# A change to a kernel

A Trainium2 kernel in Tile for eight cores. Each change is traced through the code before it is run; then its result is given, and at the end why.

## The inputs

From the reference program:

~~~python
kernel_name = 'mk_hybrid_d1_jaxref_r8_ecb210'
~~~

The reference program's inputs, by name, type and shape, before any split over the cores:

~~~text
L0_attn_a_x: bfloat16 [4, 1024, 128]
L0_attn_a_Wk: bfloat16 [128, 128]
L0_attn_a_Wq: bfloat16 [128, 128]
L0_attn_a_Wv: bfloat16 [128, 128]
L0_attn_a_Wo: bfloat16 [128, 128]
L0_attn_a_bo: bfloat16 [128]
L0_attn_a_kln_w: bfloat16 [8]
L0_attn_a_kln_b: bfloat16 [8]
L0_attn_a_qln_w: bfloat16 [8]
L0_attn_a_qln_b: bfloat16 [8]
L0_attn_b_ternary_factor_u: bfloat16 [1024, 128]
L0_attn_b_ternary_factor_v: bfloat16 [1024, 128]
L0_ffn_ln1_g: bfloat16 [128]
L0_ffn_ln1_b: bfloat16 [128]
L0_ffn_attn_w: bfloat16 [128, 128]
L0_ffn_ln2_g: bfloat16 [128]
L0_ffn_ln2_b: bfloat16 [128]
L0_ffn_gate_w: bfloat16 [8, 128]
L0_ffn_gate_proj: bfloat16 [8, 512, 128]
L0_ffn_up_proj: bfloat16 [8, 512, 128]
L0_ffn_down_proj: bfloat16 [8, 128, 512]
~~~

## The kernel

This version passes the check below. Parts that the changes do not touch are left out, as marked.

~~~python
from functools import partial as F_
from itertools import chain
import ml_dtypes
import numpy as np
import concourse.tile as tile
from concourse import bass, mybir
from concourse.kernels.custom_comms.operand import DstId, remote_transfer
from concourse.libnrt import (
    PhysicalAddress,
    get_dma_mask_from_physical,
    logical_to_physical_core_id,
)
F32 = mybir.dt.float32
BF = mybir.dt.bfloat16
HF = mybir.dt.float16
AF = mybir.ActivationFunctionType
ALU = mybir.AluOpType
AX = mybir.AxisListType
ET = mybir.EngineType
EPS = 1e-5
GROUPS = [list(range(8))]
SAFE = 75.0
def input_shard_spec():
    return {
        "L0_attn_a_x": (("core_a", "core_b"), None, None),
        "L0_attn_b_ternary_factor_u": ("hbm", None),
        "L0_attn_b_ternary_factor_v": ("hbm", None),
    }
# ... lines 29 to 46 left out
def kernel(tc, ins, outs):
    nc = tc.nc
    out = outs[0][:]
    W = {k[3:]: v[:] for k, v in ins.items()}
    x = W["attn_a_x"]
    pid = nc.partition_id()
    par = pid % 2
    cst, id32 = _consts()
    V, S, G, PE = nc.vector, nc.scalar, nc.gpsimd, nc.tensor
    from contextlib import ExitStack
    with ExitStack() as st:
        con = st.enter_context(tc.tile_pool(name="con", bufs=1))
        psF = st.enter_context(tc.tile_pool(name="psF", bufs=2, space=bass.MemoryType.PSUM))
        psV = st.enter_context(tc.tile_pool(name="psV", bufs=4, space=bass.MemoryType.PSUM))
        sm = st.enter_context(tc.tile_pool(name="sm", bufs=2))
        pd = st.enter_context(tc.tile_pool(name="pd", bufs=2, space=bass.MemoryType.DRAM))
        pstk = ExitStack()
        pf1 = pstk.enter_context(tc.tile_pool(name="pf", bufs=2))
        rst = ExitStack()
        raw = rst.enter_context(tc.tile_pool(name="raw", bufs=1))
        def vps(shape, dt=F32, nm="v"):
            return psV.tile(shape, dt, name=nm, tag="v")
        def fps(nm="f"):
            return psF.tile([128, 2, 512], F32, name=nm, tag="f")
        S.preload_act_table_set("natural_log_exp_and_others")
        xall = raw.tile([128, 8, 128], BF, name="xall")
        nc.sync.dma_start(out=xall[:, 0:4], in_=x[0, 0:512].rearrange("(n p) e -> p n e", p=128))
        nc.scalar.dma_start(out=xall[:, 4:8], in_=x[0, 512:1024].rearrange("(n p) e -> p n e", p=128))
        epst = con.tile([128, 1], F32, name="epst")
        mhalf = con.tile([128, 16], F32, name="mhalf")
        V.memset(epst[:], EPS)
        V.memset(mhalf[:], -0.5)
        LD = nc.sync.dma_start
        ident = con.tile([128, 128], BF, name="ident")
        LD(out=ident[:], in_=nc.inline_tensor(cst["ident"], name="c_ident")[:])
        identh = con.tile([128, 128], HF, name="identh")
        V.tensor_copy(out=identh[:], in_=ident[:])
        wqk = raw.tile([128, 2, 128], BF, name="wqk")
        LD(out=wqk[:, 1], in_=W["attn_a_Wk"])
        LD(out=wqk[:, 0], in_=W["attn_a_Wq"])
        hblk = raw.tile([128, 128], BF, name="hblk")
        LD(out=hblk[:], in_=nc.inline_tensor(cst["hblk"], name="c_hblk")[:])
        wv = raw.tile([128, 128], BF, name="wv")
        LD(out=wv[:], in_=W["attn_a_Wv"])
        hmask = raw.tile([128, 24], BF, name="hmask")
        LD(out=hmask[:], in_=nc.inline_tensor(cst["hmask"], name="c_hmask")[:])
        prm = raw.tile([128, 4, 8], BF, name="prm")
        for i, nm in enumerate(("qln_w", "qln_b", "kln_w", "kln_b")):
            LD(out=prm[:, i], in_=W["attn_a_" + nm].unsqueeze(0).broadcast_to([128, 8]))
        qkp = raw.tile([128, 4], F32, name="qkp")
        causal2 = raw.tile([128, 2, 64], BF, name="causal2")
        LD(out=causal2[:], in_=nc.inline_tensor(cst["causal"], name="c_causal")[:].rearrange("o p f -> p o f"))
        causal = raw.tile([128, 2, 32], BF, name="causal")
# ... lines 100 to 103 left out
        aw = raw.tile([128, 128], BF, name="aw")
        LD(out=aw[:], in_=W["ffn_attn_w"])
        gw = raw.tile([8, 128], BF, name="gw")
        LD(out=gw[:], in_=W["ffn_gate_w"])
        wgn = raw.tile([128, 32, 128], BF, name="wgn")
        wun = raw.tile([128, 32, 128], BF, name="wun")
        wdn = raw.tile([128, 8, 512], BF, name="wdn")
        lnp = con.tile([128, 4], BF, name="lnp")
        wo = raw.tile([128, 128], BF, name="wo")
        bo = raw.tile([128, 128], BF, name="bo")
        id32t = con.tile([128, 128], F32, name="id32t")
        xq = raw.tile([128, 2, 2, 128], BF, name="xq")
        xqv = x[0].rearrange("(m q p b) e -> p q m b e", m=2, q=128, p=2, b=2)
        for hf in range(2):
# ... lines 118 to 122 left out
            if hf == 0:
# ... lines 124 to 126 left out
                for i, nm in enumerate(("ln1_g", "ln1_b", "ln2_g", "ln2_b")):
                    LD(out=lnp[:, i : i + 1], in_=W["ffn_" + nm].unsqueeze(1))
                LD(
                    out=xq[:].rearrange("q m b e -> q m (b e)"),
                    in_=xqv[bass.ds(par, 1)].rearrange("o q m b e -> (o q) m (b e)"),
                )
        fu, fv = W["attn_b_ternary_factor_u"], W["attn_b_ternary_factor_v"]
        fun = con.tile([128, 4, 128], BF, name="fun")
        fvn = con.tile([128, 4, 128], BF, name="fvn")
        LD(out=fun[:], in_=fu.rearrange("(n p) e -> p n e", p=128))
        LD(out=fvn[:], in_=fv.rearrange("(n p) e -> p n e", p=128))
        lnp32 = con.tile([128, 4], F32, name="lnp32")
        xo = con.tile([128, 2, 2, 256], HF, name="xo")
        xr = [con.tile([128, 256], HF, name=f"xr{m}") for m in range(2)]
        gr = [con.tile([128, 256], HF, name=f"gr{m}") for m in range(2)]
        gs = [con.tile([128, 256], HF, name=f"gs{m}") for m in range(2)]
        orv = [con.tile([128, 8, 256], BF, name=f"orv{m}") for m in range(2)]
        omine = [con.tile([128, 256], BF, name=f"omine{m}") for m in range(2)]
        wgT = con.tile([128, 32, 128], HF, name="wgT")
        wuT = con.tile([128, 32, 128], HF, name="wuT")
        wdT = con.tile([128, 32, 128], HF, name="wdT")
        awT = con.tile([128, 128], HF, name="awT")
        gwT = con.tile([128, 8], F32, name="gwT")
        fuT = con.tile([128, 4, 128], HF, name="fuT")
        fvT = con.tile([128, 4, 128], HF, name="fvT")
        def prep_weights():
            tp = vps([128, 1024], BF)
            PE.transpose(tp[:, 0:128], aw[:], ident[:])
            PE.transpose(tp[:, 128:136], gw[:], ident[0:8, 0:8])
            V.tensor_copy(out=awT[:], in_=tp[:, 0:128])
            V.tensor_copy(out=gwT[:], in_=tp[:, 128:136])
            V.tensor_copy(out=lnp32[:], in_=lnp[:])
            yield
            wdnv = wdn[:].rearrange("h e (c i) -> h (e c) i", c=4)
            for o in range(4):
                for src, dst in ((wgn, wgT), (wun, wuT), (wdnv, wdT)):
                    tp = vps([128, 8, 128], BF)
                    for i in range(8):
                        PE.transpose(tp[:, i], src[:, 8 * o + i], ident[:])
                    V.tensor_copy(out=dst[:, 8 * o : 8 * o + 8], in_=tp[:])
                    yield
            tp = vps([128, 8, 128], BF)
            for i in range(4):
                PE.transpose(tp[:, i], fun[:, i], ident[:])
                PE.transpose(tp[:, 4 + i], fvn[:, i], ident[:])
            V.tensor_copy(out=fuT[:], in_=tp[:, 0:4])
            V.tensor_copy(out=fvT[:], in_=tp[:, 4:8])
            yield
        def bn(xt, nb, nm):
            s6 = sm.tile([128, nb, 6], F32, name="s6" + nm)
            mv = sm.tile([128, nb, 2], F32, name="mv" + nm)
            for i in range(nb):
                V.bn_stats(out=s6[:, i], in_=xt[:, i])
                V.bn_aggr(out=mv[:, i], in_=s6[:, i])
            return mv
        x1 = con.tile([128, 4, 128], F32, name="x1")
        x2 = con.tile([128, 4, 128], F32, name="x2")
        A = {}
        SC = float(1.0 / np.sqrt(8.0))
        def attn_setup(pa):
            wm = sm.tile([128, 32], F32, name="wm")
            V.tensor_reduce(
                out=wm[:], in_=wqk[:].rearrange("p a (h s) -> p (a h) s", s=8), axis=AX.X, op=ALU.add
            )
            A["wqkc"] = pa.tile([128, 2, 128], HF, name="wqkc")
            V.scalar_tensor_tensor(
                out=A["wqkc"][:].rearrange("p a (h s) -> p (a h) s", s=8),
                in0=wm[:].unsqueeze(2).broadcast_to([128, 32, 8]), scalar=-0.125,
                in1=wqk[:].rearrange("p a (h s) -> p (a h) s", s=8), op0=ALU.mult, op1=ALU.add,
            )
            pm = sm.tile([128, 4, 8], F32, name="pm")
            V.tensor_tensor(
                out=pm[:], in0=prm[:], in1=hmask[:, 16:24].unsqueeze(1).broadcast_to([128, 4, 8]), op=ALU.mult
            )
            V.tensor_reduce(out=qkp[:], in_=pm[:], axis=AX.X, op=ALU.add)
            A["wqm"] = sm.tile([128, 2, 16], F32, name="wqm")
            for a in range(2):
                V.tensor_tensor(
                    out=A["wqm"][:, a], in0=hmask[:, 0:16], in1=qkp[:, a : a + 1].broadcast_to([128, 16]), op=ALU.mult
                )
            A["kT"] = pa.tile([128, 1024], HF, name="kT")
            A["qm"] = pa.tile([128, 16, 2, 256], HF, name="qm")
            A["va"] = pa.tile([128, 8, 16, 9], BF, name="va")
            V.memset(A["va"][:, :, :, 8:9], 1.0)
            A["xb"] = pa.tile([128, 4, 128], F32, name="xb")
        def guard(pa):
            s2 = sm.tile([128, 4, 8], F32, name="g_s2")
            V.tensor_tensor(out=s2[:], in0=prm[:], in1=prm[:], op=ALU.mult)
            t = sm.tile([128, 4], F32, name="g_t")
            V.tensor_reduce(out=t[:, 0:2], in_=s2[:, 0:4:2], axis=AX.X, op=ALU.max)
            V.tensor_reduce(out=t[:, 2:4], in_=s2[:, 1:4:2], axis=AX.X, op=ALU.add)
            V.tensor_scalar(out=t[:, 0:2], in0=t[:, 0:2], scalar1=8.0, scalar2=None, op0=ALU.mult)
            half = sm.tile([128, 4], F32, name="g_half")
            V.memset(half[:], 0.5)
            G.tensor_tensor(out=t[:], in0=t[:], in1=half[:], op=ALU.pow)
            V.tensor_tensor(out=t[:, 0:2], in0=t[:, 0:2], in1=t[:, 2:4], op=ALU.add)
            V.tensor_tensor(out=t[:, 2:3], in0=t[:, 0:1], in1=t[:, 1:2], op=ALU.mult)
            V.tensor_scalar(
                out=t[:, 3:4], in0=t[:, 2:3], scalar1=SAFE * float(np.sqrt(8.0)), scalar2=None, op0=ALU.is_le
            )
            A["flag"] = pa.tile([128, 1], mybir.dt.int32, name="flag")
            V.tensor_scalar(out=A["flag"][:], in0=t[:, 3:4], scalar1=0.0, scalar2=None, op0=ALU.is_equal)
            A["x1s"] = pa.tile([128, 4, 128], F32, name="x1s")
            V.memset(A["x1s"][:], 0.0)
        def attn_true_max(pa):
            kT, qm, va = A["kT"], A["qm"], A["va"]
            mk = pa.tile([128, 2, 512], BF, name="mk_n")
            nc.sync.dma_start(
                out=mk[:].rearrange("p b k -> p (b k)"),
                in_=nc.inline_tensor(cst["cneg"], name="c_cneg")[:][bass.ds(par, 1)].rearrange("o p f -> p (o f)"),
            )
            ss = pa.tile([128, 1024], F32, name="ss")
            Ps = pa.tile([128, 1024], BF, name="Ps")
            PT = pa.tile([128, 8, 128], BF, name="PT")
            mx = pa.tile([128, 2], F32, name="mx")
            os_ = pa.tile([128, 128], HF, name="os")
            osT = pa.tile([128, 128], HF, name="osT")
            for m in range(2):
                nk = 512 * (m + 1)
                for b in range(2):
                    with tc.For_i(0, 16) as h:
                        sp = fps("sp")
                        for a in range(m + 1):
                            PE.matmul(
                                sp[:, a], lhsT=qm[:, bass.ds(h, 1), m, 128 * b : 128 * b + 128].rearrange("p o q -> p (o q)"),
                                rhs=kT[:, 512 * a : 512 * a + 512], start=True, stop=True,
                            )
                        V.tensor_tensor(out=ss[:, 512 * m : nk], in0=sp[:, m], in1=mk[:, b], op=ALU.add)
                        if m:
                            V.tensor_copy(out=ss[:, 0:512], in_=sp[:, 0])
                        V.tensor_reduce(out=mx[:, 0:1], in_=ss[:, 0:nk], axis=AX.X, op=ALU.max)
                        V.tensor_scalar(out=mx[:, 0:1], in0=mx[:, 0:1], scalar1=-SC, scalar2=None, op0=ALU.mult)
                        S.activation(Ps[:, 0:nk], ss[:, 0:nk], AF.Exp, scale=SC, bias=mx[:, 0:1])
                        tp = vps([128, 8, 128], BF)
                        for kb in range(nk // 128):
                            PE.transpose(tp[:, kb], Ps[:, 128 * kb : 128 * kb + 128], ident[:])
                        V.tensor_copy(out=PT[:, 0 : nk // 128], in_=tp[:, 0 : nk // 128])
                        av = vps([128, 9])
                        for kb in range(nk // 128):
                            PE.matmul(
                                av[:], lhsT=PT[:, kb], rhs=va[:, kb, bass.ds(h, 1)].rearrange("p o s -> p (o s)"),
                                start=(kb == 0), stop=(kb == nk // 128 - 1),
                            )
                        V.reciprocal(out=mx[:, 1:2], in_=av[:, 8:9])
                        V.tensor_scalar(
                            out=os_[:, bass.ds(h * 8, 8)], in0=av[:, 0:8], scalar1=mx[:, 1:2], scalar2=None, op0=ALU.mult
                        )
                    tp = vps([128, 128], HF)
                    PE.transpose(tp[:], os_[:], identh[:])
                    V.tensor_copy(out=osT[:], in_=tp[:])
                    po = vps([128, 128])
                    PE.matmul(po[:], lhsT=osT[:], rhs=wo[:], start=True, stop=True)
                    V.tensor_tensor(out=A["x1s"][:, 2 * m + b], in0=po[:], in1=A["xb"][:, 2 * m + b], op=ALU.add)
            V.memset(qm[:], 0.0)
        def attn_pro(pa, m):
            xm = xall[:, 4 * m : 4 * m + 4]
            mv = bn(xm, 4, "0")
            rs = sm.tile([128, 4], F32, name="rs0")
            S.activation(rs[:], mv[:, :, 1], AF.Ln, bias=epst[:])
            S.activation(rs[:], rs[:], AF.Exp, scale=-0.5)
            if m == 0:
                attn_setup(pa)
            yield
            xn = pa.tile([128, 4, 128], HF, name=f"xn{m}")
            tp = vps([128, 4, 128], HF)
            for i in range(4):
                V.tensor_scalar(
                    out=xn[:, i], in0=xm[:, i], scalar1=mv[:, i, 0:1], scalar2=rs[:, i : i + 1],
                    op0=ALU.subtract, op1=ALU.mult,
                )
                PE.transpose(tp[:, i], xn[:, i], identh[:])
            xnT = pa.tile([128, 512], HF, name=f"xnT{m}")
            V.tensor_copy(out=xnT[:], in_=tp[:].rearrange("p n e -> p (n e)"))
            yield
            kq = fps("kq")
            kqf = kq[:].rearrange("p a b -> p (a b)")[:, 0:768]
            xnqc = pa.tile([128, 256], HF, name=f"xnqc{m}")
            PE.matmul(kq[:, 0], lhsT=A["wqkc"][:, 1], rhs=xnT[:], start=True, stop=True)
            V.tensor_copy(
                out=xnqc[:].rearrange("e (b q) -> e b q", b=2),
                in_=xnT[:].rearrange("e (q p b) -> e p b q", q=128, p=2, b=2)[:, bass.ds(par, 1)].rearrange(
                    "e o b q -> e (o b) q"
                ),
            )
            PE.matmul(kq[:, 1, 0:256], lhsT=A["wqkc"][:, 0], rhs=xnqc[:], start=True, stop=True)
            sq = pa.tile([128, 768], HF, name=f"sq{m}")
            S.activation(sq[:], kqf, AF.Square, scale=0.25)
            yield
            lv = pa.tile([128, 768], F32, name=f"lv{m}")
            for lo, hi in ((0, 512), (512, 768)):
                vp = vps([128, hi - lo], F32, "vp")
                PE.matmul(vp[:], lhsT=hblk[:], rhs=sq[:, lo:hi], start=True, stop=True)
                S.activation(lv[:, lo:hi], vp[:], AF.Ln, bias=epst[:])
            S.activation(lv[:], lv[:], AF.Exp, scale=-0.5)
            yield
            vv = vps([128, 4, 128])
            for i in range(4):
                PE.matmul(vv[:, i], lhsT=xnT[:, 128 * i : 128 * i + 128], rhs=wv[:], start=True, stop=True)
            V.tensor_copy(
                out=A["va"][:, 4 * m : 4 * m + 4, :, 0:8], in_=vv[:].rearrange("p n (h s) -> p n h s", s=8)
            )
            yield
            z = pa.tile([128, 768], HF, name=f"z{m}")
            V.tensor_tensor(out=z[:], in0=kqf, in1=lv[:], op=ALU.mult)
            V.tensor_scalar(
                out=A["kT"][:, 512 * m : 512 * m + 512], in0=z[:, 0:512], scalar1=qkp[:, 2:3], scalar2=qkp[:, 3:4],
                op0=ALU.mult, op1=ALU.add,
            )
            for j in range(16):
                (G if j >= 10 else V).tensor_scalar(
                    out=A["qm"][:, j, m], in0=z[:, 512:768], scalar1=A["wqm"][:, 0, j : j + 1],
                    scalar2=A["wqm"][:, 1, j : j + 1], op0=ALU.mult, op1=ALU.add,
                )
            G.tensor_tensor(
                out=A["xb"][:, 2 * m : 2 * m + 2], in0=xq[:, m],
                in1=bo[:].unsqueeze(1).broadcast_to([128, 2, 128]), op=ALU.add,
            )
            yield
        def attn_scores(pp, m):
            kT, qm, va = A["kT"], A["qm"], A["va"]
            av = vps([128, 2, 16, 16], F32, "av")
            first = True
            prev = None
            def do_av(kb, Pv):
                nonlocal first
                for h in range(16):
                    for b in range(2):
                        PE.matmul(
                            av[:, b, h, 0:9], lhsT=Pv[:, h, b], rhs=va[:, kb, h], start=first,
                            stop=(kb == 4 * m + 3), skip_group_check=True,
                        )
                        first = False
            for kb in range(4 * m + 4):
                kd = kb - 4 * m
                qlo = 32 * kd if kd > 0 else 0
                n = 128 - qlo
                P = pp.tile([128, 32, 128], BF, name="P")
                if qlo:
                    G.memzero(P[:, :, 0:qlo])
                nh = 4 if kd <= 1 else 8
                for hp in range(16 // nh):
                    sc = fps("sc")
                    w = nh * n
                    for a in range(2):
                        for hh in range(nh // 2):
                            h = nh * hp + a * (nh // 2) + hh
                            PE.matmul(
                                sc[:, a, hh * 2 * n : (hh + 1) * 2 * n].rearrange("p (b q) -> p b q", b=2),
                                lhsT=kT[:, 128 * kb : 128 * kb + 128],
                                rhs=qm[:, h, m].rearrange("p (b q) -> p b q", b=2)[:, :, qlo:128],
                                start=True, stop=True, skip_group_check=True,
                            )
                    S.activation(
                        P[:, 2 * nh * hp : 2 * nh * (hp + 1), qlo:128].rearrange("p (a c) q -> p a c q", a=2),
                        sc[:, :, 0:w].rearrange("p a (c q) -> p a c q", q=n),
                        AF.Exp, scale=SC,
                    )
                if kd >= 0:
                    reg = P[:].rearrange("p (h b) q -> p h b q", b=2)[:, :, :, qlo : qlo + 32]
                    V.tensor_tensor(
                        out=reg, in0=reg, in1=causal[:].unsqueeze(1).broadcast_to([128, 16, 2, 32]), op=ALU.mult
                    )
                if prev:
                    do_av(*prev)
                prev = (kb, P[:].rearrange("p (h b) q -> p h b q", b=2))
                yield
            do_av(*prev)
            A["av"] = av
            yield
        def attn_tail(m):
            av = A["av"]
            rc = sm.tile([128, 2, 16], F32, name="rc")
            V.reciprocal(out=rc[:], in_=av[:, :, :, 8])
            o = sm.tile([128, 2, 128], HF, name="o")
            V.tensor_tensor(
                out=o[:].rearrange("p b (h s) -> p b h s", s=8), in0=av[:, :, :, 0:8],
                in1=rc[:].unsqueeze(3).broadcast_to([128, 2, 16, 8]), op=ALU.mult,
            )
            yield
            tp = vps([128, 2, 128], HF)
            for b in range(2):
                PE.transpose(tp[:, b], o[:, b], identh[:])
            oT = sm.tile([128, 2, 128], HF, name="oT")
            V.tensor_copy(out=oT[:], in_=tp[:])
            yield
            po = vps([128, 2, 128])
            for b in range(2):
                PE.matmul(po[:, b], lhsT=oT[:, b], rhs=wo[:], start=True, stop=True)
            V.tensor_tensor(
                out=x1[:, 2 * m : 2 * m + 2], in0=po[:], in1=A["xb"][:, 2 * m : 2 * m + 2], op=ALU.add
            )
            V.copy_predicated(
                out=x1[:, 2 * m : 2 * m + 2].rearrange("p n e -> p (n e)"),
                mask=A["flag"][:].broadcast_to([128, 256]),
                data=A["x1s"][:, 2 * m : 2 * m + 2].rearrange("p n e -> p (n e)"),
            )
            yield
        def rstd(out_, in_, n, act_rs):
            if act_rs:
                S.activation(out_, in_, AF.Ln)
                S.activation(out_, out_, AF.Exp, scale=-0.5)
            else:
                with tc.high_priority():
                    G.tensor_tensor(out=out_, in0=in_, in1=mhalf[:, 0:n], op=ALU.pow)
        def ffn_pro(pf, xt, R, use_exp=False, act_rs=False):
            mv = bn(xt, 2, "f")
            vv = sm.tile([128, 2, 2], F32, name="vv")
            V.tensor_scalar(out=vv[:, 0], in0=mv[:, :, 1], scalar1=EPS, scalar2=None, op0=ALU.add)
            V.tensor_scalar(
                out=vv[:, 1], in0=mv[:, :, 1], scalar1=1.0 + EPS, scalar2=EPS * EPS, op0=ALU.mult, op1=ALU.add
            )
            rr = sm.tile([128, 2, 2], F32, name="rr")
# ... lines 439 to 441 left out
            y = pf.tile([128, 2, 128], F32, name="y")
            l1 = pf.tile([128, 2, 128], HF, name="l1")
# ... lines 444 to 457 left out
            l1T = pf.tile([128, 2, 128], HF, name="l1T")
# ... lines 459 to 464 left out
            h = pf.tile([128, 2, 128], F32, name="h")
            V.tensor_tensor(out=h[:], in0=hp[:], in1=y[:], op=ALU.add)
            R["acc"] = pf.tile([128, 2, 128], F32, name="acc")
            G.tensor_tensor(out=R["acc"][:], in0=h[:], in1=xt, op=ALU.add)
            mv2 = bn(h, 2, "g")
            r2 = sm.tile([128, 2], F32, name="r2")
# ... lines 471 to 474 left out
            t0 = pf.tile([128, 2, 128], F32, name="t0")
# ... lines 476 to 484 left out
            tT = R["tT"] = pf.tile([128, 256], HF, name="tT")
            tT32 = pf.tile([128, 256], F32, name="tT32")
# ... lines 487 to 498 left out
            lg = sm.tile([128, 2, 8], F32, name="lg")
            V.tensor_copy(out=lg[:], in_=lp[:])
            top = sm.tile([128, 2, 8], F32, name="top")
            for i in range(2):
                V.max(out=top[:, i], in_=lg[:, i])
            s12 = sm.tile([128, 2, 1], F32, name="s12")
            V.tensor_tensor(out=s12[:], in0=top[:, :, 0:1], in1=top[:, :, 1:2], op=ALU.add)
            cw = R["cw"] = sm.tile([128, 2, 8], F32, name="cw")
# ... lines 507 to 509 left out
            mk = sm.tile([128, 2, 8], F32, name="mk")
# ... lines 511 to 520 left out
        def ffn_both(pf, R, xouts, need, done):
            items = [(m, e) for m in range(2) for e in range(8)]
            st_g, st_a = {}, {}
            def gate(m, e):
                if e == 0:
                    need(m)
                gp = fps("g")
                gv = gp[:].rearrange("p a f -> p (a f)").rearrange("p (c n) -> p c n", n=256)
                for c in range(4):
                    PE.matmul(gv[:, c], lhsT=wgT[:, 4 * e + c], rhs=R[m]["tT"][:], start=True, stop=True)
                sg = st_g[m, e] = pf.tile([128, 4, 256], HF, name="sg", bufs=3)
                S.activation(sg[:], gv, AF.Silu)
            def up_(m, e):
                act = st_a[m, e] = pf.tile([128, 4, 256], HF, name="act", bufs=3)
                for c0 in (0, 2):
                    up = vps([128, 2, 256])
                    for c in range(2):
                        PE.matmul(up[:, c], lhsT=wuT[:, 4 * e + c0 + c], rhs=R[m]["tT"][:], start=True, stop=True)
                    V.tensor_tensor(out=act[:, c0 : c0 + 2], in0=up[:], in1=st_g[m, e][:, c0 : c0 + 2], op=ALU.mult)
            def down(m, e):
                act, cw, acc = st_a[m, e], R[m]["cw"], R[m]["acc"]
                op = vps([128, 2, 128], F32, "op")
                for i in range(2):
                    for c in range(4):
                        PE.matmul(
                            op[:, i], lhsT=act[:, c, 128 * i : 128 * i + 128], rhs=wdT[:, 4 * e + c],
                            start=(c == 0), stop=(c == 3), skip_group_check=True,
                        )
                if e >= 6:
                    for i in range(2):
                        V.scalar_tensor_tensor(
                            out=xouts[m][:, i] if e == 7 else acc[:, i], in0=op[:, i], scalar=cw[:, i, e : e + 1],
                            in1=acc[:, i], op0=ALU.mult, op1=ALU.add,
                        )
                    if e == 7:
                        done(m)
                else:
                    oe = pf.tile([128, 2, 128], F32, name="oe", bufs=3)
                    for i in range(2):
                        S.mul(oe[:, i], op[:, i], cw[:, i, e : e + 1])
                    G.tensor_tensor(out=acc[:], in0=acc[:], in1=oe[:], op=ALU.add)
            gate(*items[0])
            yield
            for k, it in enumerate(items):
                if k + 1 < len(items):
                    gate(*items[k + 1])
                yield
                up_(*it)
                yield
                if k:
                    down(*items[k - 1])
                yield
            down(*items[-1])
            yield
        def mix(main, *others):
            for _ in main:
                for o in others:
                    next(o, None)
            for o in others:
                for _ in o:
                    pass
        def spread(g, n):
            for _ in g:
                for _ in range(n):
                    yield
        def wait_(n, g):
            for _ in range(n):
                yield
            yield from g
        def mix2(main, *others):
            for _ in main:
                for o in others:
                    next(o, None)
        def run(g):
            for _ in g:
                pass
        def b_pro(cc, xt, m):
            xm = xt[:, 2 * m : 2 * m + 2]
            mv = bn(xm, 2, "b")
            rb = sm.tile([128, 2], F32, name="rb")
            V.tensor_scalar(out=rb[:], in0=mv[:, :, 1], scalar1=EPS, scalar2=None, op0=ALU.add)
            with tc.high_priority():
                G.tensor_tensor(out=rb[:], in0=rb[:], in1=mhalf[:, 0:2], op=ALU.pow)
            yield
            xn = sm.tile([128, 2, 128], HF, name="xnb")
            for i in range(2):
                V.tensor_scalar(
                    out=xn[:, i], in0=xm[:, i], scalar1=mv[:, i, 0:1], scalar2=rb[:, i : i + 1],
                    op0=ALU.subtract, op1=ALU.mult,
                )
            yield
            tp = vps([128, 2, 128], HF)
            for i in range(2):
                PE.transpose(tp[:, i], xn[:, i], identh[:])
            V.tensor_copy(out=xo[:, m, 0], in_=tp[:].rearrange("p n e -> p (n e)"))
            send(cc, m, xr[m], xo[:, m, 0])
            yield
        Gsb = con.tile([128, 8, 128], F32, name="Gsb")
        def attn_b(pb, pb2, pq, cc, xt):
            xf = xo[:].rearrange("p m a f -> p (m a f)")
            live = {}
            def prep_a(cp, nm, lo, hi):
                if lo == 0:
                    live[nm, cp] = pb2.tile([128, 1024], HF, name=nm)
                wt = fuT if nm == "uT" else fvT
                ps = vps([128, hi - lo])
                PE.matmul(ps[:], lhsT=wt[:, cp], rhs=xf[:, lo:hi], start=True, stop=True)
                dst = live[nm, cp][:, lo:hi]
                if nm == "vT":
                    S.copy(dst, ps[:])
                else:
                    V.tensor_copy(out=dst, in_=ps[:])
            def prep_v(cp):
                vT = live["vT", cp]
                v1 = pb.tile([128, 8, 128], HF, name="v1")
# ... lines 636 to 641 left out
                vr = pb2.tile([128, 4, 8, 128], HF, name="vr")
                live["vr", cp] = vr
                vd = pd.tile([128, 1024], HF, name="vd")
# ... lines 645 to 650 left out
            def prep_u(cp):
                uT = live["uT", cp]
                ut = pb2.tile([128, 8, 128], HF, name="ut")
                live["ut", cp] = ut
                tp = vps([128, 8, 128], HF)
                for i in range(8):
                    PE.transpose(tp[:, i], uT[:, 128 * i : 128 * i + 128], identh[:])
                V.tensor_copy(out=ut[:], in_=tp[:])
            def f_mm(cp, sb, th):
                if ("qt", cp) not in live:
                    live["qt", cp] = pb2.tile([128, 2, 8, 2, 512], HF, name="qt")
                qh = live["qh", cp, sb, th] = pq.tile([128, 2, 512], HF, name="qh")
# ... lines 663 to 671 left out
            def f_tr(cp, sb, th):
                V.transpose(
                    out=live["qt", cp][:, th, sb].rearrange("p c f -> p (c f)").bitcast(F32),
                    in_=live["qh", cp, sb, th][:].rearrange("p c f -> p (c f)").bitcast(F32),
                )
            def v2_step(cp, th, s0, s1):
# ... lines 678 to 688 left out
                if ("v2s", cp) not in live:
                    live["v2s", cp] = pb2.tile([128, 2, 512], HF, name="v2s")
# ... lines 691 to 693 left out
            def v1_step(cp, q):
# ... lines 695 to 698 left out
                for Jr in range(2 * q, 2 * q + 2):
                    J = Jr
# ... lines 701 to 710 left out
                if q == 7:
                    v1s = pb.tile([128, 8, 4, 32], HF, name="v1s")
# ... lines 713 to 717 left out
            OWN, PEER = (0, 1, 4, 5), (2, 3, 6, 7)
            def proj(cp, blocks, dst, add=None):
                v1s, v2s = live["v1s", cp], live["v2s", cp]
                nb_ = len(blocks)
# ... lines 722 to 737 left out
            def proj_all(cp, own):
                d = Gsb[:, 0:4] if own else Gsb[:, 4:8]
                proj(cp, OWN if own else PEER, d, (xt[:] if own else None) if cp == 0 else d)
            def proj_last(m):
                sl = slice(4 + 2 * m, 6 + 2 * m)
                proj(3, PEER[2 * m : 2 * m + 2], gs[m][:].rearrange("p (n e) -> p n e", n=2), Gsb[:, sl])
                send(cc, 2 + m, gr[m], gs[m][:])
                d = Gsb[:, 2 * m : 2 * m + 2]
                proj(3, OWN[2 * m : 2 * m + 2], d, d)
            pend = []
            def steps(*ss):
                for t_ in ss:
                    f_mm(*t_)
                    pend.append(F_(f_tr, *t_))
            with tc.manual_schedule(engines={ET.PE, ET.DVE}):
# ... lines 753 to 777 left out
                for cp in range(4):
                    pv, nx = cp - 1, cp + 1
                    P = [[] for _ in range(8)]
# ... lines 781 to 811 left out
                proj_last(1)
        def send(cc, slot, dst, src):
            for arm in tc.SwitchCoreId([ET.Pool], n=512):
                node = arm.node_id_4
# ... lines 816 to 821 left out
                cc.remote_dma_fused(
                    [
                        remote_transfer(
                            dst_ids=[DstId(rid=pa_.rid, pnc=pa_.pnc)], dma_engine_mask=mask,
                            remote_sem=cc.sems[slot].sem, src=src, dst=dst[:],
                        )
                    ]
                )
            cc.wait_inc(cc.sems[slot], 16, acquire=[dst[:]])
        ov = out.rearrange("t (m q p b) e -> m q t (p b e)", m=2, q=128, p=2, b=2)
        def finish(cc, m, xm):
            V.tensor_copy(out=omine[m][:], in_=xm.rearrange("p n e -> p (n e)"))
            cc.remote_dma_broadcast_einops(orv[m][:], omine[m][:], remote_sem=cc.sems[4 + m], repeat="R p f -> S p R f")
        def store(cc, m):
            cc.wait_inc(cc.sems[4 + m], 16, acquire=[orv[m][:]])
            nc.sync.dma_start(
                out=ov[m], in_=orv[m][:].rearrange("q (t p) f -> q t (p f)", p=2)
            )
        shared = [t[:] for t in xr + gr + orv]
        with tc.collective(replica_groups=GROUPS, shared_outs=shared, sems=6) as cc:
            pf = pf1
            R = [{}, {}]
            pa = rst.enter_context(tc.tile_pool(name="pa", bufs=1))
            pp = rst.enter_context(tc.tile_pool(name="pp", bufs=4))
            pw = prep_weights()
            ap0, ap1 = attn_pro(pa, 0), attn_pro(pa, 1)
            next(ap0)
            mix(ap0, ap1)
            guard(pa)
            unsafe = nc.values_load(A["flag"][0:1, 0:1], min_val=0, max_val=1)
            with tc.If(unsafe > 0):
                attn_true_max(pa)
            mix2(attn_scores(pp, 0), pw)
            fp0 = chain(attn_tail(0), ffn_pro(pf, x1[:, 0:2], R[0], use_exp=True))
            mix2(attn_scores(pp, 1), fp0, fp0, pw, fp0, fp0)
            run(pw)
            run(fp0)
            with tc.manual_schedule(engines={ET.PE, ET.DVE}):
                ch = chain(attn_tail(1), ffn_pro(pf, x1[:, 2:4], R[1]))
                bq = []
                def need(m):
                    if m:
                        run(ch)
                def done(m):
                    if m == 0:
                        bq.append(spread(b_pro(cc, x2, 0), 3))
                mo = ffn_both(pf, R, [x2[:, 0:2], x2[:, 2:4]], need, done)
                for k, _ in enumerate(mo):
                    if k >= 2:
                        next(ch, None)
                    if bq:
                        next(bq[0], None)
                run(bq[0])
            rst.close()
            pstk.close()
            with tc.tile_pool(name="pb", bufs=1) as pb, tc.tile_pool(name="pb2", bufs=2) as pb2, tc.tile_pool(name="pq", bufs=16) as pq:
                attn_b(pb, pb2, pq, cc, x2)
            with tc.tile_pool(name="pf2", bufs=2) as pf:
                R = [{}, {}]
                x3, x4 = x1, x2
                def x3_(m):
                    V.tensor_tensor(
                        out=x3[:, 2 * m : 2 * m + 2], in0=gr[m][:].rearrange("p (n e) -> p n e", n=2),
                        in1=Gsb[:, 2 * m : 2 * m + 2], op=ALU.add,
                    )
                    yield
                with tc.manual_schedule(engines={ET.PE, ET.DVE}):
                    run(x3_(0))
                    run(ffn_pro(pf, x3[:, 0:2], R[0]))
                    ch = chain(x3_(1), ffn_pro(pf, x3[:, 2:4], R[1]))
                    def need(m):
                        if m:
                            run(ch)
                    def done(m):
                        finish(cc, m, x4[:, 2 * m : 2 * m + 2])
# ... lines 897 to 901 left out
~~~

## The check

Each version is built for the chip and then run in the instruction-level simulator with its race detector on. The run must end, and the outputs must be finite and agree with the reference within bounds. A version can fail by a data race, a semaphore race, a deadlock, NaN or inf, wrong values, a read of memory that it has not written, or a refusal by the build. The simulator fills memory that was never written with NaN and refuses most reads of bytes that still belong to an earlier tile. Tile gives a tile its slot at its first write; tiles of one tag take their slots in the order in which the code first writes them, while other ready work may be reordered; a deadlock over slots is found when the kernel is built.

## Change 1, to the kernel above

~~~diff
--- before.py
+++ after.py
@@ -149,7 +149,7 @@
         gwT = con.tile([128, 8], F32, name="gwT")
         fuT = con.tile([128, 4, 128], HF, name="fuT")
         fvT = con.tile([128, 4, 128], HF, name="fvT")
-        def prep_weights():
+        def prep_small():
             tp = vps([128, 1024], BF)
             PE.transpose(tp[:, 0:128], aw[:], ident[:])
             PE.transpose(tp[:, 128:136], gw[:], ident[0:8, 0:8])
@@ -157,18 +157,24 @@
             V.tensor_copy(out=gwT[:], in_=tp[:, 128:136])
             V.tensor_copy(out=lnp32[:], in_=lnp[:])
             yield
+        def prep_weights(lo, hi):
             wdnv = wdn[:].rearrange("h e (c i) -> h (e c) i", c=4)
-            for o in range(4):
+            for o in range(lo, hi):
                 for src, dst in ((wgn, wgT), (wun, wuT), (wdnv, wdT)):
                     tp = vps([128, 8, 128], BF)
                     for i in range(8):
                         PE.transpose(tp[:, i], src[:, 8 * o + i], ident[:])
+                        if i == 3:
+                            yield
                     V.tensor_copy(out=dst[:, 8 * o : 8 * o + 8], in_=tp[:])
                     yield
+        def prep_b():
             tp = vps([128, 8, 128], BF)
             for i in range(4):
                 PE.transpose(tp[:, i], fun[:, i], ident[:])
                 PE.transpose(tp[:, 4 + i], fvn[:, i], ident[:])
+                if i == 1:
+                    yield
             V.tensor_copy(out=fuT[:], in_=tp[:, 0:4])
             V.tensor_copy(out=fvT[:], in_=tp[:, 4:8])
             yield
@@ -177,6 +183,7 @@
             mv = sm.tile([128, nb, 2], F32, name="mv" + nm)
             for i in range(nb):
                 V.bn_stats(out=s6[:, i], in_=xt[:, i])
+            for i in range(nb):
                 V.bn_aggr(out=mv[:, i], in_=s6[:, i])
             return mv
         x1 = con.tile([128, 4, 128], F32, name="x1")
@@ -215,19 +222,15 @@
             t = sm.tile([128, 4], F32, name="g_t")
             V.tensor_reduce(out=t[:, 0:2], in_=s2[:, 0:4:2], axis=AX.X, op=ALU.max)
             V.tensor_reduce(out=t[:, 2:4], in_=s2[:, 1:4:2], axis=AX.X, op=ALU.add)
-            V.tensor_scalar(out=t[:, 0:2], in0=t[:, 0:2], scalar1=8.0, scalar2=None, op0=ALU.mult)
-            half = sm.tile([128, 4], F32, name="g_half")
-            V.memset(half[:], 0.5)
-            G.tensor_tensor(out=t[:], in0=t[:], in1=half[:], op=ALU.pow)
-            V.tensor_tensor(out=t[:, 0:2], in0=t[:, 0:2], in1=t[:, 2:4], op=ALU.add)
+            V.scalar_tensor_tensor(
+                out=t[:, 0:2], in0=t[:, 0:2], scalar=8.0, in1=t[:, 2:4], op0=ALU.mult, op1=ALU.add
+            )
             V.tensor_tensor(out=t[:, 2:3], in0=t[:, 0:1], in1=t[:, 1:2], op=ALU.mult)
-            V.tensor_scalar(
-                out=t[:, 3:4], in0=t[:, 2:3], scalar1=SAFE * float(np.sqrt(8.0)), scalar2=None, op0=ALU.is_le
-            )
+            V.tensor_scalar(out=t[:, 3:4], in0=t[:, 2:3], scalar1=SAFE * SAFE * 2.0, scalar2=None, op0=ALU.is_le)
             A["flag"] = pa.tile([128, 1], mybir.dt.int32, name="flag")
             V.tensor_scalar(out=A["flag"][:], in0=t[:, 3:4], scalar1=0.0, scalar2=None, op0=ALU.is_equal)
-            A["x1s"] = pa.tile([128, 4, 128], F32, name="x1s")
-            V.memset(A["x1s"][:], 0.0)
+            A["os"] = pa.tile([128, 4, 128], HF, name="os")
+            G.memset(A["os"][:], 0.0)
         def attn_true_max(pa):
             kT, qm, va = A["kT"], A["qm"], A["va"]
             mk = pa.tile([128, 2, 512], BF, name="mk_n")
@@ -239,21 +242,19 @@
             Ps = pa.tile([128, 1024], BF, name="Ps")
             PT = pa.tile([128, 8, 128], BF, name="PT")
             mx = pa.tile([128, 2], F32, name="mx")
-            os_ = pa.tile([128, 128], HF, name="os")
-            osT = pa.tile([128, 128], HF, name="osT")
             for m in range(2):
                 nk = 512 * (m + 1)
                 for b in range(2):
                     with tc.For_i(0, 16) as h:
-                        sp = fps("sp")
+                        sp = [vps([128, 512], F32, "sp") for _ in range(m + 1)]
                         for a in range(m + 1):
                             PE.matmul(
-                                sp[:, a], lhsT=qm[:, bass.ds(h, 1), m, 128 * b : 128 * b + 128].rearrange("p o q -> p (o q)"),
+                                sp[a][:], lhsT=qm[:, bass.ds(h, 1), m, 128 * b : 128 * b + 128].rearrange("p o q -> p (o q)"),
                                 rhs=kT[:, 512 * a : 512 * a + 512], start=True, stop=True,
                             )
-                        V.tensor_tensor(out=ss[:, 512 * m : nk], in0=sp[:, m], in1=mk[:, b], op=ALU.add)
+                        V.tensor_tensor(out=ss[:, 512 * m : nk], in0=sp[m][:], in1=mk[:, b], op=ALU.add)
                         if m:
-                            V.tensor_copy(out=ss[:, 0:512], in_=sp[:, 0])
+                            V.tensor_copy(out=ss[:, 0:512], in_=sp[0][:])
                         V.tensor_reduce(out=mx[:, 0:1], in_=ss[:, 0:nk], axis=AX.X, op=ALU.max)
                         V.tensor_scalar(out=mx[:, 0:1], in0=mx[:, 0:1], scalar1=-SC, scalar2=None, op0=ALU.mult)
                         S.activation(Ps[:, 0:nk], ss[:, 0:nk], AF.Exp, scale=SC, bias=mx[:, 0:1])
@@ -269,15 +270,9 @@
                             )
                         V.reciprocal(out=mx[:, 1:2], in_=av[:, 8:9])
                         V.tensor_scalar(
-                            out=os_[:, bass.ds(h * 8, 8)], in0=av[:, 0:8], scalar1=mx[:, 1:2], scalar2=None, op0=ALU.mult
+                            out=A["os"][:, 2 * m + b, bass.ds(h * 8, 8)], in0=av[:, 0:8], scalar1=mx[:, 1:2], scalar2=None, op0=ALU.mult
                         )
-                    tp = vps([128, 128], HF)
-                    PE.transpose(tp[:], os_[:], identh[:])
-                    V.tensor_copy(out=osT[:], in_=tp[:])
-                    po = vps([128, 128])
-                    PE.matmul(po[:], lhsT=osT[:], rhs=wo[:], start=True, stop=True)
-                    V.tensor_tensor(out=A["x1s"][:, 2 * m + b], in0=po[:], in1=A["xb"][:, 2 * m + b], op=ALU.add)
-            V.memset(qm[:], 0.0)
+            V.memset(A["wqm"][:], 0.0)
         def attn_pro(pa, m):
             xm = xall[:, 4 * m : 4 * m + 4]
             mv = bn(xm, 4, "0")
@@ -300,15 +295,14 @@
             yield
             kq = fps("kq")
             kqf = kq[:].rearrange("p a b -> p (a b)")[:, 0:768]
-            xnqc = pa.tile([128, 256], HF, name=f"xnqc{m}")
             PE.matmul(kq[:, 0], lhsT=A["wqkc"][:, 1], rhs=xnT[:], start=True, stop=True)
-            V.tensor_copy(
-                out=xnqc[:].rearrange("e (b q) -> e b q", b=2),
-                in_=xnT[:].rearrange("e (q p b) -> e p b q", q=128, p=2, b=2)[:, bass.ds(par, 1)].rearrange(
+            PE.matmul(
+                kq[:, 1, 0:256].rearrange("e (b q) -> e b q", b=2), lhsT=A["wqkc"][:, 0],
+                rhs=xnT[:].rearrange("e (q p b) -> e p b q", q=128, p=2, b=2)[:, bass.ds(par, 1)].rearrange(
                     "e o b q -> e (o b) q"
                 ),
-            )
-            PE.matmul(kq[:, 1, 0:256], lhsT=A["wqkc"][:, 0], rhs=xnqc[:], start=True, stop=True)
+                start=True, stop=True,
+            )
             sq = pa.tile([128, 768], HF, name=f"sq{m}")
             S.activation(sq[:], kqf, AF.Square, scale=0.25)
             yield
@@ -325,7 +319,10 @@
             V.tensor_copy(
                 out=A["va"][:, 4 * m : 4 * m + 4, :, 0:8], in_=vv[:].rearrange("p n (h s) -> p n h s", s=8)
             )
-            yield
+            A["fin", m] = (kqf, lv)
+            yield
+        def attn_fin(pa, m):
+            kqf, lv = A["fin", m]
             z = pa.tile([128, 768], HF, name=f"z{m}")
             V.tensor_tensor(out=z[:], in0=kqf, in1=lv[:], op=ALU.mult)
             V.tensor_scalar(
@@ -337,64 +334,70 @@
                     out=A["qm"][:, j, m], in0=z[:, 512:768], scalar1=A["wqm"][:, 0, j : j + 1],
                     scalar2=A["wqm"][:, 1, j : j + 1], op0=ALU.mult, op1=ALU.add,
                 )
-            G.tensor_tensor(
-                out=A["xb"][:, 2 * m : 2 * m + 2], in0=xq[:, m],
-                in1=bo[:].unsqueeze(1).broadcast_to([128, 2, 128]), op=ALU.add,
-            )
-            yield
-        def attn_scores(pp, m):
+        def resid():
+            for m in range(2):
+                G.tensor_tensor(
+                    out=A["xb"][:, 2 * m : 2 * m + 2], in0=xq[:, m],
+                    in1=bo[:].unsqueeze(1).broadcast_to([128, 2, 128]), op=ALU.add,
+                )
+        def attn_scores(pp, fill):
             kT, qm, va = A["kT"], A["qm"], A["va"]
-            av = vps([128, 2, 16, 16], F32, "av")
-            first = True
-            prev = None
-            def do_av(kb, Pv):
-                nonlocal first
-                for h in range(16):
+            avs = []
+            todo = []
+            started = set()
+            def do_av(m, kb, Pv, c):
+                av = A["av", m]
+                for h in range(4 * c, 4 * c + 4):
                     for b in range(2):
                         PE.matmul(
-                            av[:, b, h, 0:9], lhsT=Pv[:, h, b], rhs=va[:, kb, h], start=first,
+                            av[:, b, h, 0:9], lhsT=Pv[:, h, b], rhs=va[:, kb, h], start=m not in started,
                             stop=(kb == 4 * m + 3), skip_group_check=True,
                         )
-                        first = False
-            for kb in range(4 * m + 4):
-                kd = kb - 4 * m
-                qlo = 32 * kd if kd > 0 else 0
-                n = 128 - qlo
-                P = pp.tile([128, 32, 128], BF, name="P")
-                if qlo:
-                    G.memzero(P[:, :, 0:qlo])
-                nh = 4 if kd <= 1 else 8
-                for hp in range(16 // nh):
-                    sc = fps("sc")
-                    w = nh * n
-                    for a in range(2):
-                        for hh in range(nh // 2):
-                            h = nh * hp + a * (nh // 2) + hh
-                            PE.matmul(
-                                sc[:, a, hh * 2 * n : (hh + 1) * 2 * n].rearrange("p (b q) -> p b q", b=2),
-                                lhsT=kT[:, 128 * kb : 128 * kb + 128],
-                                rhs=qm[:, h, m].rearrange("p (b q) -> p b q", b=2)[:, :, qlo:128],
-                                start=True, stop=True, skip_group_check=True,
-                            )
-                    S.activation(
-                        P[:, 2 * nh * hp : 2 * nh * (hp + 1), qlo:128].rearrange("p (a c) q -> p a c q", a=2),
-                        sc[:, :, 0:w].rearrange("p a (c q) -> p a c q", q=n),
-                        AF.Exp, scale=SC,
-                    )
-                if kd >= 0:
-                    reg = P[:].rearrange("p (h b) q -> p h b q", b=2)[:, :, :, qlo : qlo + 32]
-                    V.tensor_tensor(
-                        out=reg, in0=reg, in1=causal[:].unsqueeze(1).broadcast_to([128, 16, 2, 32]), op=ALU.mult
-                    )
-                if prev:
-                    do_av(*prev)
-                prev = (kb, P[:].rearrange("p (h b) q -> p h b q", b=2))
-                yield
-            do_av(*prev)
-            A["av"] = av
-            yield
+                        started.add(m)
+            slot = 0
+            for m in range(2):
+                A["av", m] = vps([128, 2, 16, 16], F32, "av")
+                for kb in range(4 * m + 4):
+                    kd = kb - 4 * m
+                    qlo = 32 * kd if kd > 0 else 0
+                    n = 128 - qlo
+                    P = pp.tile([128, 32, 128], BF, name="P")
+                    if qlo:
+                        G.memzero(P[:, :, 0:qlo])
+                    nh = 4 if kd <= 1 else 8
+                    for hp in range(16 // nh):
+                        sc = fps("sc")
+                        w = nh * n
+                        for a in range(2):
+                            for hh in range(nh // 2):
+                                h = nh * hp + a * (nh // 2) + hh
+                                PE.matmul(
+                                    sc[:, a, hh * 2 * n : (hh + 1) * 2 * n].rearrange("p (b q) -> p b q", b=2),
+                                    lhsT=kT[:, 128 * kb : 128 * kb + 128],
+                                    rhs=qm[:, h, m].rearrange("p (b q) -> p b q", b=2)[:, :, qlo:128],
+                                    start=True, stop=True, skip_group_check=True,
+                                )
+                        S.activation(
+                            P[:, 2 * nh * hp : 2 * nh * (hp + 1), qlo:128].rearrange("p (a c) q -> p a c q", a=2),
+                            sc[:, :, 0:w].rearrange("p a (c q) -> p a c q", q=n),
+                            AF.Exp, scale=SC,
+                        )
+                        slot += 1
+                        for _ in range(nh // 4):
+                            if todo and todo[0][0] <= slot - 2:
+                                todo.pop(0)[1]()
+                        fill(m, kb, hp)
+                    if kd >= 0:
+                        reg = P[:].rearrange("p (h b) q -> p h b q", b=2)[:, :, :, qlo : qlo + 32]
+                        V.tensor_tensor(
+                            out=reg, in0=reg, in1=causal[:].unsqueeze(1).broadcast_to([128, 16, 2, 32]), op=ALU.mult
+                        )
+                    Pv = P[:].rearrange("p (h b) q -> p h b q", b=2)
+                    todo += [(slot, F_(do_av, m, kb, Pv, c)) for c in range(4)]
+            for _, f in todo:
+                f()
         def attn_tail(m):
-            av = A["av"]
+            av = A["av", m]
             rc = sm.tile([128, 2, 16], F32, name="rc")
             V.reciprocal(out=rc[:], in_=av[:, :, :, 8])
             o = sm.tile([128, 2, 128], HF, name="o")
@@ -402,6 +405,10 @@
                 out=o[:].rearrange("p b (h s) -> p b h s", s=8), in0=av[:, :, :, 0:8],
                 in1=rc[:].unsqueeze(3).broadcast_to([128, 2, 16, 8]), op=ALU.mult,
             )
+            V.copy_predicated(
+                out=o[:].rearrange("p b e -> p (b e)"), mask=A["flag"][:].broadcast_to([128, 256]),
+                data=A["os"][:, 2 * m : 2 * m + 2].rearrange("p b e -> p (b e)"),
+            )
             yield
             tp = vps([128, 2, 128], HF)
             for b in range(2):
@@ -414,11 +421,6 @@
                 PE.matmul(po[:, b], lhsT=oT[:, b], rhs=wo[:], start=True, stop=True)
             V.tensor_tensor(
                 out=x1[:, 2 * m : 2 * m + 2], in0=po[:], in1=A["xb"][:, 2 * m : 2 * m + 2], op=ALU.add
-            )
-            V.copy_predicated(
-                out=x1[:, 2 * m : 2 * m + 2].rearrange("p n e -> p (n e)"),
-                mask=A["flag"][:].broadcast_to([128, 256]),
-                data=A["x1s"][:, 2 * m : 2 * m + 2].rearrange("p n e -> p (n e)"),
             )
             yield
         def rstd(out_, in_, n, act_rs):
@@ -843,20 +845,31 @@
             R = [{}, {}]
             pa = rst.enter_context(tc.tile_pool(name="pa", bufs=1))
             pp = rst.enter_context(tc.tile_pool(name="pp", bufs=4))
-            pw = prep_weights()
             ap0, ap1 = attn_pro(pa, 0), attn_pro(pa, 1)
             next(ap0)
+            guard(pa)
             mix(ap0, ap1)
-            guard(pa)
             unsafe = nc.values_load(A["flag"][0:1, 0:1], min_val=0, max_val=1)
             with tc.If(unsafe > 0):
+                attn_fin(pa, 0)
+                attn_fin(pa, 1)
                 attn_true_max(pa)
-            mix2(attn_scores(pp, 0), pw)
-            fp0 = chain(attn_tail(0), ffn_pro(pf, x1[:, 0:2], R[0], use_exp=True))
-            mix2(attn_scores(pp, 1), fp0, fp0, pw, fp0, fp0)
-            run(pw)
-            run(fp0)
             with tc.manual_schedule(engines={ET.PE, ET.DVE}):
+                attn_fin(pa, 0)
+                attn_fin(pa, 1)
+                resid()
+                pw = chain(prep_small(), prep_weights(0, 2))
+                fp0 = chain(attn_tail(0), ffn_pro(pf, x1[:, 0:2], R[0], use_exp=True))
+                def fill(m, kb, hp):
+                    if m == 0 and kb == 0 or m == 1 and (kb < 4 and hp % 2 or kb in (4, 5)):
+                        next(pw, None)
+                    if m == 1 and kb >= 2:
+                        next(fp0, None)
+                attn_scores(pp, fill)
+                run(pw)
+                run(fp0)
+            with tc.manual_schedule(engines={ET.PE, ET.DVE}):
+                pw = chain(prep_weights(2, 4), prep_b())
                 ch = chain(attn_tail(1), ffn_pro(pf, x1[:, 2:4], R[1]))
                 bq = []
                 def need(m):
@@ -867,8 +880,9 @@
                         bq.append(spread(b_pro(cc, x2, 0), 3))
                 mo = ffn_both(pf, R, [x2[:, 0:2], x2[:, 2:4]], need, done)
                 for k, _ in enumerate(mo):
-                    if k >= 2:
-                        next(ch, None)
+                    next(ch, None)
+                    if k % 3:
+                        next(pw, None)
                     if bq:
                         next(bq[0], None)
                 run(bq[0])
~~~

### Trace

1. Hunks in order.
- `prep_weights` is split into `prep_small`, `prep_weights(lo, hi)` and `prep_b`. A "v" PSUM tile is now held half written across a yield.
- `bn` runs all its stats, then all its aggregates.
- `guard` uses squared norms without `pow`. `x1s` becomes `os`, [128,4,128] HF, cleared by Pool.
- `attn_true_max` puts scores in "v" tiles, writes `A["os"]` and ends by zeroing `wqm`.
- `attn_pro` drops `xnqc`; the PE reads `xnT` with a strided run-time slice. `A["fin", m]` passes `kqf` and `lv` to the new `attn_fin`.
- `resid` writes `xb`.
- `attn_scores` covers both m with a `todo` queue and a `fill` callback.
- `attn_tail` applies `copy_predicated` to `o`.
- The driver runs `attn_fin` inside the If and again after it, with PE and DVE in manual order. The second half of the weights is prepared during `ffn_both`.

2. `bn`: each `s6[:, i]` is written before its aggregate reads it, so only order moves. Closed.

3. Does the guard still bound the scores? Before, (√(8·max w²)+√Σb²) for q times the same for k had to be at most SAFE·√8. Now the product of (8·max w²+Σb²) must be at most 2·SAFE². Since (a+b)² ≤ 2(a²+b²), the old squared product is at most 4·2·SAFE² = 8·SAFE², which is the old limit. The in-place `t[:, 0:2]` reads the same columns it writes, and `t[:, 2:3]` is overwritten only after the sums were read. The flag is sound.

4. Does every read of `kqf` find its data? Both m use `fps("kq")`, so both "f" slots stay held from `attn_pro` to the last `attn_fin`. Between these, only `attn_true_max` could want "f", and it now uses `vps([128, 512], F32, "sp")`. For m=1 its body has sp0, sp1, tp and av: four "v" tiles for four slots, each read before the next trip. `vp` and `vv` were read earlier. In the manual block `attn_fin` reads both kq tiles before the first `sc`. No hold-up.

5. Unsafe path: `attn_fin` fills `kT` and `qm`, true max fills all 128 columns of each `A["os"][:, 2*m+b]` over 16 trips of 8, and `V.memset(A["wqm"][:], 0.0)` makes the second `attn_fin` write qm = z·0+0. Scores are 0 and exp gives 1, finite; then `o` takes `os`. On the safe path `os` holds the Pool zeros and the flag keeps `o`. `z` is reallocated under the same tag with bufs=1, and the second tile waits for the readers of the first. The values agree.

6. New PE operand: `xnT` as "e p b q" with p sliced by `par` gives [128, 2, 128], steps 1 and 4 elements, against output `kq[:, 1, 0:256]` as [128, 2, 128]. That is 256 columns in one bank, the partition dimension stays first, and the dtype is HF. The Trainium skill's PSUM page limits a matmul output to one 2 KiB bank; 1 KiB fits. A run-time slice on PE already occurs with `bass.ds(h, 1)`. Legal on the printed evidence; whether `par` lives on PE is the one thing taken from `nc.partition_id()` being engine-neutral.

7. Is `av` of m=0 finished before `attn_tail(0)` is traced? Run the queue. After kb0 slot=4, four entries tagged 4. kb1: slots 6, 7, 8 pop c0, c1, c2; four entries tagged 8 join. kb2 (nh=8): slot 9 pops 4/c3, slot 10 pops 8/c0 and c1; tag 10 joins. kb3: slot 11 pops 8/c2 and c3, slot 12 pops 10/c0 and c1; tag 12 joins. m=1 kb0: slots 13 to 16 pop 10/c2, 10/c3, 12/c0, 12/c1. kb1: slots 17 and 18 pop 12/c2 and c3, the last of m=0. `fill` first calls `next(fp0)` at m=1, kb=2, slot 21. All sums are traced earlier, so Tile orders the read after them.

8. Accumulation bits: `start=m not in started` is true for only the first matmul of each m, and `started.add(m)` follows it at once. The bank is 2·16·16·4 = 2048 bytes, all of one tile, M=128. The skill's PSUM page says the first clears the bank's bits and later matmuls overwrite clear elements; interleaved work uses other banks. Columns 9 to 15 are never read. Correct sums.

9. P pool, four slots: at steady state two entries of the previous block remain when a new block joins. At m=1 kb3, kb1's and kb2's P are live beside it. No PE wait on a later PE instruction arises.

10. "v" slots in the first manual block. `av1` is first written at slot 19 (16/c0), `av0` is released by the first `fp0` step at slot 21. Between them there are av0, av1 and a half-written `tp`: three. Afterwards av1, `tp` and the tail's tile: three. `pw` has 13 steps: 4 at m=0 kb0, then 2 per kb in m=1 kb0 to kb3 (12), the last at kb4 hp0. `tp` is held after even steps, so in `ffn_pro` it overlaps only its earliest steps. The tiles of `ffn_pro` are partly left out; the printed lines show no shortage.

11. Second block: av1 goes at k=0 with `next(ch, None)`; held `tp` plus one transient `up` or `op` leave two for `ch`. The trace order gives PE and DVE consistent orders. No cycle in view.

12. Are weights transposed before use? The first block covers o=0,1: e=0..3. In the second, `pw` steps at k=1,2,4,5,7,8 finish o=2 by k=8; `gate(0,4)` is traced after body k=9. o=3's gate weights end with step 8 at k=11, before `gate(0,6)` (after k=15); up weights at k=14, before `up_(0,6)` (after k=18); down at k=17, before `down(0,6)`. `prep_b` ends at k=20, well inside the 50 yields. `prep_small` runs in the first `fill`, before `fp0` needs `awT`. Closed by count.

13. `copy_predicated` on HF `o` with HF `os` and an int32 mask: data and output dtypes agree, all in SBUF starting at partition 0, so the quadrant rule of the vector page is met. The Trainium skill does not give mask dtype rules; this stays a small residue. `o` is fully written just before.

14. `resid` writes `xb` before `attn_tail` adds it, and true max no longer reads `xb`. SBUF shrinks: `x1s`, `xnqc` and `osT` are gone.

15. Weighing: no fault was found. The riskiest new access is the tail's read of `av0` while the queue is still draining, closed by `if todo and todo[0][0] <= slot - 2` emptying m=0 at slot 18 against the read at slot 21. The remaining doubts are slot use in unseen parts of `ffn_pro` and the narrow predicated copy. The forecast is a pass.

Verdict before the run: it passes the check (chance of passing: 77 in 100).

### Result

The version passed the check.

## Why change 1 passed

A near version deadlocked:

~~~text
concourse.bass_interp.DeadlockException: Deadlock detected!
Tile sp_399 (needed by I-387, BassTileLoopBlock from kernel.py::248) is waiting for a slot of tag 'f' of pool 'psF' (bufs=2); all of that tag's slots are held by kq_278, kq_303.
If the tiles on a line above must be live at the same time, raise bufs= for their tag or give some of them another tag.
Core 0, ins I-418, BassTileLoopBlock from kernel.py::248 deadlocked waiting for instruction I-403, InstTensorScalarPtr from kernel.py::259 to complete in instruction I-418
Core 0, ins I-418, BassTileLoopBlock from kernel.py::248 deadlocked waiting for instruction I-416, InstReciprocal from kernel.py::271 to complete in instruction I-418
[cut]
~~~

From that version to this one:

~~~diff
--- before.py
+++ after.py
@@ -247,13 +247,13 @@
                 for b in range(2):
                     with tc.For_i(0, 16) as h:
-                        sp = fps("sp")
+                        sp = [vps([128, 512], F32, "sp") for _ in range(m + 1)]
                         for a in range(m + 1):
                             PE.matmul(
-                                sp[:, a], lhsT=qm[:, bass.ds(h, 1), m, 128 * b : 128 * b + 128].rearrange("p o q -> p (o q)"),
+                                sp[a][:], lhsT=qm[:, bass.ds(h, 1), m, 128 * b : 128 * b + 128].rearrange("p o q -> p (o q)"),
                                 rhs=kT[:, 512 * a : 512 * a + 512], start=True, stop=True,
                             )
-                        V.tensor_tensor(out=ss[:, 512 * m : nk], in0=sp[:, m], in1=mk[:, b], op=ALU.add)
+                        V.tensor_tensor(out=ss[:, 512 * m : nk], in0=sp[m][:], in1=mk[:, b], op=ALU.add)
                         if m:
-                            V.tensor_copy(out=ss[:, 0:512], in_=sp[:, 0])
+                            V.tensor_copy(out=ss[:, 0:512], in_=sp[0][:])
                         V.tensor_reduce(out=mx[:, 0:1], in_=ss[:, 0:nk], axis=AX.X, op=ALU.max)
                         V.tensor_scalar(out=mx[:, 0:1], in0=mx[:, 0:1], scalar1=-SC, scalar2=None, op0=ALU.mult)
@@ -859,5 +859,5 @@
                 attn_fin(pa, 1)
                 resid()
-                pw = chain(prep_weights(0, 2), prep_small())
+                pw = chain(prep_small(), prep_weights(0, 2))
                 fp0 = chain(attn_tail(0), ffn_pro(pf, x1[:, 0:2], R[0], use_exp=True))
                 def fill(m, kb, hp):
~~~

The likeliest break is the "f" tag of `psF` (bufs=2). Each `attn_pro` takes one slot with `kq = fps("kq")`. The change moves the last read of `kqf` into `attn_fin`, which also runs after the If in the manual block. Both slots are therefore still owed a read while `attn_true_max` is traced. Before the change `attn_pro` read `kqf` into `z` itself, so the slots were free by then.

The near version still wrote `sp = fps("sp")` in that loop. Its message says `sp_399`, needed by the loop block I-387, waits for tag 'f' with all slots "held by kq_278, kq_303". The release would come only from `attn_fin` behind the block, so the wait cannot end. I-418 waiting on I-403 and I-416 is likely a consequence.

The passing line is `sp = [vps([128, 512], F32, "sp") for _ in range(m + 1)]`. At m=1 a trip uses two `sp`, `tp` and `av`, four "v" tiles for bufs=4, and no earlier "v" tile is owed a read. The rule, from message and code: a slot stays held until its tile's last access (here a read), wherever that is traced.

The near version also ran `prep_small()` last; its effect was not run.

On a chip. No chip run of this version is shown, and a pass in the simulator leaves that open.

The trace in hindsight. The forecast was right. Step 4 decided it: both "f" slots are held to the last `attn_fin`, and true max now needs four "v" tiles for four slots. The near run confirms the first half; the pass confirms the second.

Step 12 has one false number: "before `up_(0,6)` (after k=18)". That call is traced after body k=19, so the weights ready at k=14 are still in time. The queue counts of steps 7 and 10 (slots 18, 19, 21) and the 13 and 14 generator steps recount correctly.

Step 15 ranked the `av0` read as the riskiest access; the near run shows the slot hold of step 4 broke first. The result settles the doubts of steps 6 and 13 for the build and simulator, and steps 10 and 11 on slots, which rested partly on left-out `ffn_pro` lines.

To carry over. When a change moves a tile's last read past a conditional or loop, list the tiles of its tag first written in between and count them against `bufs`, including the fallback branch that normal inputs never take.
